# A change to a kernel

A Trainium2 kernel in raw Bass. Each change is traced through the code before it is run; then its result is given, and at the end why.

## The inputs

From the reference program:

~~~python
kernel_name = 'mk_pixart_resid_d1_seqx_r4_2f8f26'
~~~

The reference program's inputs, by name, type and shape:

~~~text
x: float32 [2, 1024, 256]
ctx_1024: float32 [2, 154, 256]
condB_tau: float32 [2]
fside_BxS2_0: float32 [2, 154]
L0_xcond_Wq: float32 [256, 256]
L0_xcond_bq: float32 [256]
L0_xcond_Wk: float32 [256, 256]
L0_xcond_bk: float32 [256]
L0_xcond_Wv: float32 [256, 256]
L0_xcond_bv: float32 [256]
L0_xcond_Wo: float32 [256, 256]
L0_xcond_bo: float32 [256]
L0_ffn_router_w: float32 [256, 8]
L0_ffn_router_b: float32 [8]
L0_ffn_w1: float32 [8, 256, 2048]
L0_ffn_b1: float32 [8, 2048]
L0_ffn_w2: float32 [8, 1024, 256]
L0_ffn_b2: float32 [8, 256]
~~~

## The kernel

This version passes the check below. Parts that the changes do not touch are left out, as marked.

~~~python
from contextlib import ExitStack
import numpy as np
import concourse.bass as bass
from concourse import mybir
ALU = mybir.AluOpType
ACT = mybir.ActivationFunctionType
AX_X = mybir.AxisListType.X
F32 = mybir.dt.float32
BF16 = mybir.dt.bfloat16
I32 = mybir.dt.int32
U32 = mybir.dt.uint32
P = 128
BATCH, SEQ, DIM = 2, 1024, 256
HEADS, HDIM = 16, 16
CTX = 154
CTX_PAD = 160
HEAD_ROWS = 128
REST = CTX - HEAD_ROWS
EXPERTS, HIDDEN = 8, 1024
EPS = 1e-5
SCALE = HDIM ** -0.5
TOKENS = BATCH * SEQ
TILES = TOKENS // P
CHUNK = 512
CHUNKS = TOKENS // CHUNK
CHUNKS_LAST = CHUNKS - 1
TPC = CHUNK // P
KD = DIM // P
GROUPS = HEADS // 4
SLOT_TILES = TOKENS // P + EXPERTS - 1
QUARTERS = 4
HQ = HIDDEN // QUARTERS
KH = HQ // P
HIDDEN_BLOCKS = 2 * KH
BANK = 512
Q_PARTS = (0, 0, 0, 1, 1, 2)
K_PARTS = (0, 1, 2, 0, 1, 0)
SPLIT = len(Q_PARTS) * HDIM
STACK = SPLIT + 3
STACK_T = STACK + 3
HEADS_PER_BANK = BANK // CTX
HALF_BANKS = -(-(HEADS // KD) // HEADS_PER_BANK)
SCORE_BANKS = KD * HALF_BANKS
UNITS_PER_GROUP = 5
UNITS = GROUPS * UNITS_PER_GROUP
EXPERT_W = KD * 2 * HQ + KH * DIM
EARLY_EXPERTS = 2
MAX_AT = 0
UNIT_AT = 5
OUT_PERIOD = 4
TURN_O, NORMALISE, TURN_ON, COPY_ON, PROJECT, RESIDUAL, NORM2, TURN_X2, COPY_X2, ROUTE, LOGITS = 2, 3, 4, 5, 5, 6, 8, 10, 11, 12, 13
STATS1_AT = {2: (-1, 1), 3: (0, 2)}
NORM1_AT = {2: (-1, 5), 3: (0, 6)}
Q_AT = {1: (-1, 2), 2: (-1, 11), 3: (0, 9)}
TURN_X, PROJECT_0, PROJECT_1, LESS_HIGH_0, LESS_HIGH_1, LESS_MID_0, LESS_MID_1 = 0, 2, 4, 5, 6, 8, 9
HALF = HEADS // KD
PAIRS = len(Q_PARTS)
PROBS = 6
WARM_UPS = 20
GATHERS = 4
RING = 3
ROUND_AT = 1.5 * 2.0 ** 30
MAX_TILES = TOKENS // P
ARGMAX_AT = {0: (CHUNKS_LAST, 2), 1: (CHUNKS_LAST, 6)}
RANK_AT = {0: (CHUNKS_LAST, 3), 1: (CHUNKS_LAST, 7)}
PLACE_AT = {0: (CHUNKS_LAST, 4), 1: (CHUNKS_LAST, 8)}
def constants():
    p = np.arange(P)
    parts = {
        "ident": np.eye(P),
        "upper": (p[:, None] < p[None, :]) * 1.0,
        "minus_lane": np.tile(-p, (P, 1)),
        "first_expert": np.tile(EXPERTS - np.arange(EXPERTS), (P, 1)),
        "room_rounded": np.tile(ROUND_AT + P * p, (P, 1)),
        "token_number": P * np.arange(TILES)[None, :] + p[:, None] + 1,
        "slot_start": np.tile(P * np.arange(SLOT_TILES), (P, 1)),
        "room_start": np.tile(TOKENS * np.arange(EXPERTS), (P, 1)),
        "of_expert": (p[:, None] // MAX_TILES == np.arange(EXPERTS)[None, :]) * 1.0,
        "within_room": P * (p % MAX_TILES)[:, None],
        "one8": np.ones((P, EXPERTS)),
        "spare_row": 1 + TOKENS + np.stack([np.tile(p[:, None], (1, SLOT_TILES)),
# ... lines 82 to 86 left out
        spans[name] = (at, at + a.shape[1])
        at += a.shape[1]
    return np.concatenate([np.asarray(a, np.float32) for a in parts.values()], axis=1), spans
CONSTANTS, SPANS = constants()
def build(nc, x, ctx_t, tau, delta, wq, bq, wk, bk, wv, bv, wo, bo, rw, rb, weights, b1, b2, const, ones, minus_ones, out,
          q_parts, k_parts, d_parts, rows):
    ctx = ExitStack()
    early = ExitStack()
    with ctx:
        def sb(name, shape, dt=F32, stack=ctx):
            return stack.enter_context(nc.sbuf_tensor(name, shape, dt))
        def bank(name):
            return ctx.enter_context(nc.psum_tensor(name, [P, BANK], F32))
        def sem(name):
            return ctx.enter_context(nc.semaphore(name))
        consts = sb("consts", [P, CONSTANTS.shape[1]])
        slot_row = sb("slot_row", [P, 2, SLOT_TILES], U32)
        tile_expert = sb("tile_expert", [1, SLOT_TILES], I32)
        def const_of(name):
            return consts[:, SPANS[name][0]:SPANS[name][1]]
        ident = const_of("ident")
        ident_b = sb("ident_b", [P, P], BF16)[:, :]
        b1_sb = sb("b1_sb", [P, QUARTERS * EXPERTS, HIDDEN_BLOCKS])
        sb("first_experts", [P, EARLY_EXPERTS * EXPERT_W], stack=early)
        q_stack = sb("q_stack", [P, 3, HEADS, CHUNK], BF16, early)
        xn = sb("xn", [P, 2, TPC, DIM], stack=early)
        xn_t = sb("xn_t", [P, KD, CHUNK], stack=early)
        q_split = sb("q_split", [P, 2, KD, 3, CHUNK], BF16, early)
        k_stack = sb("k_stack", [P, BATCH, HEADS, CTX_PAD], BF16, early)
        wq_by_digit = sb("wq_by_digit", [P, KD, DIM], stack=early)
        minus_ident_b = sb("minus_ident_b", [P, P], BF16, early)
        row_max = sb("row_max", [P, 2, TPC, HEADS], stack=early)
        max_rest = sb("max_rest", [P, TPC, HEADS], stack=early)
        max_split = sb("max_split", [P, TPC, 3, HEADS], BF16, early)
        max_t = sb("max_t", [P, 2, CHUNK], BF16, early)
        v_main = sb("v_main", [P, BATCH, HEADS, 32], stack=early)
        v_rest = sb("v_rest", [P, BATCH, GROUPS, 4, 32], stack=early)
        x_sb = sb("x_sb", [P, TILES, DIM], stack=early)
        row_buf = sb("row_buf", [P, TPC, 2 * DIM], stack=early)
        bo_sb = sb("bo_sb", [P, DIM], stack=early)
        wo_sb = sb("wo_sb", [P, KD, DIM], stack=early)
        rw_sb = sb("rw_sb", [P, KD, EXPERTS], stack=early)
        rb_sb = sb("rb_sb", [P, EXPERTS], stack=early)
        bq_sb = sb("bq_sb", [P, KD], stack=early)
        bk_sb = sb("bk_sb", [P, KD], stack=early)
        bv_sb = sb("bv_sb", [P, DIM], stack=early)
        tau_sb = sb("tau_sb", [P, BATCH], stack=early)
        stats1 = sb("stats1", [P, TILES, 6], stack=early)
        mv1 = sb("mv1", [P, TILES, 2], stack=early)
        var1 = sb("var1", [P, TILES], stack=early)
        rstd1 = sb("rstd1", [P, TILES], stack=early)
        stats2 = sb("stats2", [P, TILES, 6], stack=early)
        mv2 = sb("mv2", [P, TILES, 2], stack=early)
        var2 = sb("var2", [P, TILES], stack=early)
        rstd2 = sb("rstd2", [P, TILES], stack=early)
        warm = sb("warm", [P, CHUNK], BF16, early)
        minus_half = sb("minus_half", [P, TPC], stack=early)
        logits = sb("logits", [P, TILES, EXPERTS], stack=early)
        upper_b = sb("upper_b", [P, P], BF16, early)
        ones_b = sb("ones_b", [P, P], BF16, early)
        setup = early.enter_context(ExitStack())
        q_rest = sb("q_rest", [P, KD, CHUNK], stack=setup)
        wq_sb = sb("wq_sb", [P, KD, DIM], stack=setup)
        wk_sb = sb("wk_sb", [P, KD, DIM], stack=setup)
        wk_by_digit = sb("wk_by_digit", [P, KD, DIM], stack=setup)
        wv_sb = sb("wv_sb", [P, KD, DIM], stack=setup)
        v_tmp = sb("v_tmp", [P, BATCH, 2, DIM], stack=setup)
        ctx_sb = sb("ctx_sb", [P, KD, BATCH, CTX_PAD], stack=setup)
        k_full = sb("k_full", [P, BATCH, KD, CTX_PAD], stack=setup)
        k_rest = sb("k_rest", [P, BATCH, KD, CTX_PAD], stack=setup)
        k_split = sb("k_split", [P, BATCH, KD, 3, CTX_PAD], BF16, setup)
        delta_sb = sb("delta_sb", [BATCH, CTX], stack=setup)
        delta_rest = sb("delta_rest", [BATCH, CTX], stack=setup)
        delta_split = sb("delta_split", [BATCH, 3, CTX], BF16, setup)
        setup.close()
        probs = sb("probs", [P, PROBS, CHUNK], stack=early)
        attn_t = sb("attn_t", [P, 2, GROUPS, CHUNK], stack=early)
        inverse = sb("inverse", [P, TPC, HEADS], stack=early)
        attn = sb("attn", [P, TPC, DIM], stack=early)
# ... lines 166 to 170 left out
        before = sb("before", [P, CHUNKS, EXPERTS], BF16, early)
# ... lines 172 to 201 left out
        banks = [bank(f"bank{n}") for n in range(8)]
        score_ps, st_ps, o_ps, work_ps = banks[0:2], banks[2:4], banks[4:6], banks[6:8]
        h_ps, y_ps, xin_ps = banks[0:3], banks[3:6], banks[6:8]
        s_ident = sem("s_ident")
# ... lines 206 to 266 left out
        max_done = sem("max_done")
# ... lines 268 to 280 left out
        logits_ready = sem("logits_ready")
        logits_done = sem("logits_done")
# ... lines 283 to 285 left out
        rank_read = sem("rank_read")
# ... lines 287 to 304 left out
        def stack_slot(c):
            return (c + 2) % 3
        def route_due(c, i, table):
            return [chunk for chunk, at in table.items() if (c, i) == at]
        def out_ps(t):
            n = t % TPC if t >= TILES - TPC else 0
            return (work_ps, score_ps, st_ps, o_ps)[n]
        def slot_used(sem_of, engine, n, j):
            if j < RING:
                back = j + SLOT_TILES - max(i for i in range(SLOT_TILES) if i % RING == j)
            else:
                back = RING
            if not isinstance(n, int) or n >= back:
                engine.wait_ge(sem_of, n - back + 1)
        STEPS = SCORE_BANKS * TPC
        SCHEDULE = [(c, i) for c in range(-1, CHUNKS) for i in range(STEPS)] + [(CHUNKS, 0), (CHUNKS, 1)]
        def due(c, i, step):
            chunk, n = divmod(STEPS * (c - 1) + i - step, STEPS)
            return [TPC * chunk + n // OUT_PERIOD] if 0 <= chunk < CHUNKS - 1 and n in range(0, TPC * OUT_PERIOD, OUT_PERIOD) else []
        def score_bank(c, i):
            return (score_ps + st_ps)[i % 4] if c == 0 else score_ps[i % 2]
        def unit_due(c, i, lag):
            chunk, unit = divmod(STEPS * c + i - UNIT_AT - lag, STEPS)
            return [(chunk, unit)] if 0 <= chunk < CHUNKS and unit < UNITS else []
        def q_due(c, i, step):
            return [chunk for chunk, at in Q_AT.items() if STEPS * c + i == STEPS * at[0] + at[1] + step]
        def ln_due(c, i, table):
            return [chunk for chunk, at in table.items() if (c, i) == at]
        def q_ps(c):
            return o_ps if c == 2 else work_ps
        def stack_at(h):
            return KD * (h % HALF) + h // HALF
        def score_step(i):
            bank_of, t = divmod(i, TPC)
            m, n = divmod(bank_of, HALF_BANKS)
            first = HEADS_PER_BANK * n
            return t, m, first, min(HEADS_PER_BANK, HALF - first)
        def by_digit(w, m):
            return w[:, :, P * m:P * (m + 1)].rearrange("p k (h d) -> p k d h", d=HDIM)
        @block.sync
        def _(sp):
            def load_x(c):
                sp.dma_start(x_sb[:, TPC * c:TPC * (c + 1), :],
                             x[CHUNK * c:CHUNK * (c + 1), :].rearrange("(t p) d -> p t d", p=P)).then_inc(s_x[c], 16)
            load_x(0)
            sp.dma_start(wk_sb[:, :, :], wk.rearrange("(k p) n -> p k n", p=P)).then_inc(s_k_inputs, 16)
# ... lines 351 to 357 left out
            def q_rows(c, n):
                return q_stack[n:SPLIT:PAIRS, stack_slot(c), :, :]
            def load_first_q(m):
                for n, part in enumerate(Q_PARTS):
                    if part == 0:
                        continue
                    if n == Q_PARTS.index(1):
                        sp.wait_ge(first_mid, m + 1)
                    if n == Q_PARTS.index(2):
                        sp.wait_ge(first_low, m + 1)
                    sp.dma_start(q_rows(0, n)[:, m::KD, :], q_split[:, 0, m, part, :]).then_inc(first_q_loaded[m], 16)
            def load_q(c):
                if c >= 3:
                    sp.wait_ge(st_ready, UNITS * (c - 2))
                for n, part in enumerate(Q_PARTS):
                    if n == 0:
                        sp.wait_ge(q_high, KD * (c + 1))
                    if n == Q_PARTS.index(1):
                        sp.wait_ge(q_mid, KD * c)
                    if n == Q_PARTS.index(2):
                        sp.wait_ge(q_low, KD * c)
                    sp.dma_start(q_rows(c, n), q_split[:, c % 2, :, part, :]).then_inc(q_loaded[c], 16)
            def load_k(b):
                sp.wait_ge(k_split_done, b + 1)
                for n, part in enumerate(K_PARTS):
                    sp.dma_start(k_stack[n:SPLIT:PAIRS, b, :, 0:CTX], k_split[:, b, :, part, 0:CTX]).then_inc(k_loaded[b], 16)
            def load_d(b):
                src = d_parts[b].rearrange("w (o s) -> w o s", o=1).to_broadcast([3, HEADS, CTX])
                sp.dma_start(k_stack[SPLIT:STACK, b, :, 0:CTX], src).then_inc(k_loaded[b], 16)
            def store_rows(t):
                sp.wait_ge(ln2_done, t + 1)
                sp.dma_start(rows[P * t:P * (t + 1), :], row_buf[:, t % TPC, :]).then_inc(rows_stored[t % TPC], 16)
            def load_experts(q, first, last):
                for e in range(first, last):
                    sp.dma_start(w_sb[:, (q % 2) * EXPERTS + e, :], weights[q, :, e, :]).then_inc(s_quarter[q], 16)
# ... lines 393 to 445 left out
        def _(pool):
            pool.memset(row_buf[:, 0, :], 0.0).then_inc(pool_ready, 1)
            pool.memset(minus_half[:, :], -0.5).then_inc(pool_ready, 1)
            pool.memset(k_stack[0:STACK, :, :, CTX:CTX_PAD], 0.0).then_inc(pool_ready, 1)
            pool.memset(v_main[:, :, :, :], 0.0).then_inc(pool_ready, 1)
            pool.memset(v_rest[:, :, :, :, :], 0.0).then_inc(pool_ready, 1)
            def power(var, rstd, mv, t0, n, signal):
                pool.tensor_scalar(var[:, t0:t0 + n], mv[:, t0:t0 + n, 1], EPS, None, ALU.add).then_inc(pool_step, 1)
                count[0] += 1
                pool.wait_ge(pool_step, count[0])
                pool.tensor_tensor(rstd[:, t0:t0 + n], var[:, t0:t0 + n], minus_half[:, 0:n],
                                   ALU.pow).then_inc(signal, 1)
            count = [0]
            def power1(c):
                pool.wait_ge(ln1_stats, c + 1)
                if c == 0:
                    pool.wait_ge(pool_ready, 2)
                power(var1, rstd1, mv1, TPC * c, TPC, rstd1_done)
            def add_bo(c):
                pool.wait_ge(ln1_done, c + 1)
                if c == 0:
                    pool.wait_ge(s_out_weights, 64)
                at = x_sb[:, TPC * c:TPC * (c + 1), :]
                pool.tensor_tensor(at, at, bo_sb[:, :].rearrange("p (o n) -> p o n", o=1).to_broadcast([P, TPC, DIM]),
                                   ALU.add).then_inc(x_biased, 1)
            def power2(t):
                pool.wait_ge(ln2_stats, t + 1)
                power(var2, rstd2, mv2, t, 1, rstd2_done)
            def load_ones(c, signal):
                pool.dma_start(q_stack[SPLIT:STACK, stack_slot(c), :, :].rearrange("p h s -> p (h s)"), ones).then_inc(signal, 16)
# ... lines 476 to 499 left out
            def split_k1(out, *ins):
                pool.wait_ge(k1_step, split_k1.done)
                split_k1.done += 1
                if len(ins) == 1:
                    return pool.tensor_copy(out, ins[0])
                return pool.tensor_tensor(out, ins[0], ins[1], ALU.subtract)
# ... lines 506 to 529 left out
            def gather(j):
                if j >= GATHERS:
                    pool.wait_ge(xin_ready, j - GATHERS + 1)
                    pool.wait_ge(y_started, j - GATHERS + 1)
                pool.indirect_dma_start(slot_in[:, j % GATHERS, :], None, rows,
                                        bass.IndirectOffsetOnAxis(slot_row[:, 0, j:j + 1], 0)).then_inc(gathered[j % GATHERS], 16)
            for j in range(GATHERS):
                gather(j)
            pool.wait_ge(s_biases, 32)
            for j in range(SLOT_TILES):
                expert = pool.value_load(tile_expert[0:1, j:j + 1], min_val=0, max_val=EXPERTS - 1)
                pool.wait_ge(gathered[j % GATHERS], 16 * (j // GATHERS + 1))
                pool.tensor_tensor(y_acc[:, j, :], slot_in[:, j % GATHERS, DIM:2 * DIM],
                                   b2_sb[:, bass.ds(expert, 1), :].rearrange("p o n -> p (o n)"),
                                   ALU.add).then_inc(y_started, 1)
                if j + GATHERS < SLOT_TILES:
                    gather(j + GATHERS)
            for j in range(SLOT_TILES):
                pool.wait_ge(y_added, SLOT_TILES * (QUARTERS - 1) + j + 1)
                pool.indirect_dma_start(out, bass.IndirectOffsetOnAxis(slot_row[:, 1, j:j + 1], 0), y_acc[:, j, :],
                                        None).then_inc(s_out, 16)
            pool.wait_ge(s_out, 16 * SLOT_TILES)
        @block.tensor
        def _(pe):
            pe.wait_ge(warm_ready, 1)
            for _ in range(WARM_UPS):
                pe.matmul(st_ps[0][:, :], warm[:, 0:P], warm[:, :], start=True, stop=True)
            def turn_x(c):
                pe.wait_ge(ln1_done, c + 1)
                if c == 1:
                    pe.wait_ge(q_rest_done, KD)
                if c == 2:
                    pe.wait_ge(k_full_done, KD)
                if c == 3:
                    pe.wait_ge(q_low, KD)
                    pe.wait_ge(mt_copied, 1)
                for k in range(KD):
                    for t in range(TPC):
                        ins = pe.transpose(q_ps(c)[k][:, P * t:P * (t + 1)], xn[:, c % 2, t, P * k:P * (k + 1)], ident)
                    ins.then_inc(xt_ready, 1)
            def project_q(c, m):
                pe.wait_ge(xt_copied, KD * (c + 1))
                if c == 0:
                    pe.wait_ge(wq_ready, KD)
                for k in range(KD):
                    ins = pe.matmul(q_ps(c)[m][:, :], wq_by_digit[:, k, P * m:P * (m + 1)], xn_t[:, k, :],
                                    start=(k == 0), stop=(k == KD - 1))
                ins.then_inc(q_ready, 1)
            def less(c, m, part):
                if part == 0:
                    pe.wait_ge(q_high, KD * c + m + 1)
                    pe.wait_ge(minus_ready, 1)
                else:
                    pe.wait_ge(q_mid, KD * (c - 1) + m + 1)
                pe.matmul(q_ps(c)[m][:, :], minus_ident_b[:, :], q_split[:, c % 2, m, part, :], start=False, stop=True,
                          skip_group_check=True).then_inc(q_less, 1)
            def scores(c, i):
                n = STEPS * c + i
                if n == 0:
                    pe.wait_ge(pool_ready, 5)
# ... lines 590 to 600 left out
                if c == 0 and n >= 4:
                    pe.wait_ge(max_done, n - 3)
                if c > 0:
                    pe.wait_ge(max_done, n - 1)
                t, m, first, heads = score_step(i)
                for n in range(heads):
                    at = KD * (first + n) + m
                    ins = pe.matmul(score_bank(c, i)[:, CTX * n:CTX * (n + 1)],
                                    q_stack[0:STACK, stack_slot(c), at, P * t:P * (t + 1)],
                                    k_stack[0:STACK, c // 2, at, 0:CTX], start=True, stop=True)
                ins.then_inc(score_ready, 1)
            def turn_max(c):
                pe.wait_ge(max_parts, c + 1)
                pe.wait_ge(ident_ready, 1)
                if c >= 2:
                    pe.wait_ge(x2t_copied, TPC * (c - 1))
                pe.wait_ge(q_low, KD * (CHUNKS - 1 if c >= 1 else 1))
                turned = work_ps[1][0:3 * HEADS, 0:CHUNK // 2].bitcast(BF16)
                for t in range(TPC):
                    ins = pe.transpose(turned[:, P * t:P * (t + 1)],
                                       max_split[:, t, :, :].rearrange("p w h -> p (w h)"), ident_b)
                ins.then_inc(mt_ready, 1)
            def scores_t(c, u):
# ... lines 624 to 632 left out
                if j < 0:
                    for j in range(4):
                        ins = pe.matmul(st_ps[n % 2][32 * j:32 * j + 32, :],
                                        k_stack[0:STACK_T, c // 2, stack_at(4 * g + j), HEAD_ROWS:CTX_PAD],
                                        q_stack[0:STACK_T, stack_slot(c), stack_at(4 * g + j), :], start=True, stop=True)
                else:
                    ins = pe.matmul(st_ps[n % 2][:, :], k_stack[0:STACK_T, c // 2, stack_at(4 * g + j), 0:HEAD_ROWS],
                                    q_stack[0:STACK_T, stack_slot(c), stack_at(4 * g + j), :], start=True, stop=True)
                ins.then_inc(st_ready, 1)
            def values_rest(c, g):
                group = GROUPS * c + g
                pe.wait_ge(probs_ready, UNITS_PER_GROUP * group + 1)
                if group == 0:
                    pe.wait_ge(q_low, KD * 2)
                if group >= 2:
                    pe.wait_ge(o_copied, group - 1)
                pe.matmul(o_ps[group % 2][:, :], v_rest[:, c // 2, g, :, :].rearrange("p j n -> p (j n)"),
                          probs[:, UNITS_PER_GROUP * group % PROBS, :], start=True, stop=False,
                          skip_group_check=True).then_inc(pv_done, 1)
            def values(c, g):
                group = GROUPS * c + g
                n = UNITS_PER_GROUP * group + 1
                pe.wait_ge(probs_ready, n + 4)
                for j in range(4):
                    pe.matmul(o_ps[group % 2][32 * j:32 * j + 32, :], v_main[:, c // 2, 4 * g + j, :],
                              probs[:, (n + j) % PROBS, :], start=False, stop=True,
                              skip_group_check=True).then_inc(pv_done, 1)
            def rank(c, ps):
                pe.wait_ge(onehot_done, c + 1)
                pe.wait_ge(before_done, c + 1)
                if c == 0:
                    pe.wait_ge(max_done, STEPS * CHUNKS)
                if c == 1:
                    pe.wait_ge(rank_read, 1)
                if c == 2:
                    pe.wait_ge(on_ready, TILES)
                def all_tiles(ap, n):
                    return ap.rearrange("p (o e) -> p o e", o=1).to_broadcast([P, n, EXPERTS])
                ranks = ps[:, 0:TPC * EXPERTS]
                if c == CHUNKS - 1:
                    totals = ps[:, TPC * EXPERTS:(TPC + 1) * EXPERTS]
                    pe.matmul(totals, ones_b[:, :], before[:, c, :], start=True, stop=False)
                    for t in range(TPC):
                        pe.matmul(totals, ones_b[:, :], onehot_b[:, TPC * c + t, :], start=False, stop=(t == TPC - 1))
                pe.matmul(ranks, upper_b[:, :], onehot_b[:, TPC * c:TPC * (c + 1), :].rearrange("p t e -> p (t e)"),
                          start=True, stop=False)
                for t in range(TPC - 1):
                    pe.matmul(ranks[:, EXPERTS * (t + 1):].rearrange("p (t e) -> p t e", e=EXPERTS), ones_b[:, :],
                              all_tiles(onehot_b[:, TPC * c + t, :], TPC - 1 - t), start=False, stop=False)
                pe.matmul(ranks.rearrange("p (t e) -> p t e", e=EXPERTS), ones_b[:, :], all_tiles(before[:, c, :], TPC),
                          start=False, stop=True).then_inc(rank_ready, 1)
            def collect(first, last, ps, signal):
                for t in range(first, last):
                    pe.wait_ge(hots_done, t + 1)
                    ins = pe.matmul(ps[:, 0:P], room_hot[:, t, :], token_at[:, t, :], start=(t == first), stop=(t == last - 1))
                ins.then_inc(signal, 1)
            def turn_o(t):
# ... lines 690 to 695 left out
                if c == CHUNKS - 1:
                    pe.wait_ge(rank_read, CHUNKS - 2)
                    pe.wait_ge(max_done, STEPS * CHUNKS)
                    pe.wait_ge(probs_ready, UNITS * CHUNKS)
                pe.wait_ge(q_low, KD * (CHUNKS - 1))
# ... lines 701 to 704 left out
            def turn_on(t):
                pe.wait_ge(on_ready, t + 1)
                if t > 0 and t % TPC == 0:
                    pe.wait_ge(x2t_copied, t)
                elif t % TPC >= 2 and t < TILES - TPC:
                    pe.wait_ge(x2t_copied, t - 1)
                pe.wait_ge(mt_copied, min(t // TPC + 2, CHUNKS))
                for k in range(KD):
                    ins = pe.transpose(out_ps(t)[1][:, P * k:P * (k + 1)], attn[:, t % TPC, P * k:P * (k + 1)], ident)
                ins.then_inc(on_turned, 1)
            def project_out(t):
                pe.wait_ge(on_copied, t + 1)
                if t % TPC >= 2 and t < TILES - TPC:
                    pe.wait_ge(logits_done, t - 1)
                if t == TILES - 1:
                    pe.wait_ge(rank_read, CHUNKS - 1)
                if t == 0:
                    pe.wait_ge(s_out_weights, 64)
                for k in range(KD):
                    ins = pe.matmul(out_ps(t)[0][:, 0:DIM], attn_nt[:, t % TPC, k, :], wo_sb[:, k, :],
                                    start=(k == 0), stop=(k == KD - 1))
                ins.then_inc(proj_ready, 1)
            def turn_x2(t):
                pe.wait_ge(ln2_done, t + 1)
                if t % TPC < TPC - 1 and t < TILES - TPC:
                    pe.wait_ge(on_copied, t + 2)
                if t == TILES - 1:
                    pe.wait_ge(first_copied, 1)
                for k in range(KD):
                    ins = pe.transpose(out_ps(t)[1][:, P * k:P * (k + 1)], row_buf[:, t % TPC, P * k:P * (k + 1)], ident)
                ins.then_inc(x2t_ready, 1)
            def route(t):
# ... lines 737 to 747 left out
                ins.then_inc(logits_ready, 1)
            def project_k(b, ps):
                for m in range(KD):
                    for k in range(KD):
                        ins = pe.matmul(ps[m][:, 0:CTX_PAD], wk_by_digit[:, k, P * m:P * (m + 1)], ctx_sb[:, k, b, :],
                                        start=(k == 0), stop=(k == KD - 1))
                    ins.then_inc(k_ready, 1)
            pe.wait_ge(wk_ready, KD)
            project_k(0, score_ps)
            pe.wait_ge(s_ident, 16)
            turn_x(0)
            for m in range(KD):
                project_q(0, m)
            project_k(1, o_ps)
            pe.wait_ge(s_v_inputs, 32)
            for b in range(BATCH):
                for k in range(KD):
                    ins = pe.matmul(st_ps[b][:, 0:DIM], ctx_sb[:, k, b, 0:HEAD_ROWS], wv_sb[:, k, :],
                                    start=(k == 0), stop=(k == KD - 1))
                for j in range(4):
                    for k in range(KD):
                        ins = pe.matmul(st_ps[b][32 * j:32 * j + 32, DIM:2 * DIM], ctx_sb[:, k, b, HEAD_ROWS:CTX_PAD],
                                        wv_sb[:, k, :], start=(k == 0), stop=(k == KD - 1))
                ins.then_inc(v_ready, 1)
            pe.wait_ge(k_split_done, 1)
            for c, i in SCHEDULE:
                for at, do in ((TURN_X, turn_x), (PROJECT_0, lambda chunk: project_q(chunk, 0)),
                               (PROJECT_1, lambda chunk: project_q(chunk, 1)),
                               (LESS_HIGH_0, lambda chunk: less(chunk, 0, 0)), (LESS_HIGH_1, lambda chunk: less(chunk, 1, 0)),
                               (LESS_MID_0, lambda chunk: less(chunk, 0, 1)), (LESS_MID_1, lambda chunk: less(chunk, 1, 1))):
                    for chunk in q_due(c, i, at):
                        do(chunk)
                if c + 1 < CHUNKS:
                    scores(c + 1, i)
                for chunk, unit in unit_due(c, i, 0):
                    scores_t(chunk, unit)
                for chunk, unit in unit_due(c, i, 1):
                    if unit % UNITS_PER_GROUP == 0:
                        values_rest(chunk, unit // UNITS_PER_GROUP)
                    if unit % UNITS_PER_GROUP == UNITS_PER_GROUP - 1:
                        values(chunk, unit // UNITS_PER_GROUP)
                for chunk in route_due(c, i, RANK_AT):
                    rank(chunk, score_ps[0])
                if 0 <= c < CHUNKS and i == MAX_AT:
                    turn_max(c)
                for at, step in ((ROUTE, route), (TURN_O, turn_o), (PROJECT, project_out), (TURN_X2, turn_x2),
                                 (TURN_ON, turn_on)):
                    for t in due(c, i, at):
                        step(t)
            for step in (turn_o, turn_on):
                for t in range(TILES - TPC, TILES):
                    step(t)
            for t in range(TILES - TPC, TILES):
                if t == TILES - 1:
                    rank(CHUNKS - 2, out_ps(t)[0])
                project_out(t)
            pe.wait_ge(on_copied, TILES)
            collect(0, TILES - TPC, out_ps(TILES - 1)[1], first_ready)
            for step in (turn_x2, route):
                for t in range(TILES - TPC, TILES):
                    step(t)
            rank(CHUNKS - 1, score_ps[0])
            collect(TILES - TPC, TILES, work_ps[1], rest_ready)
            pe.wait_ge(rooms_done, 2)
            pe.matmul(st_ps[0][:, 0:SLOT_TILES], room_tokens[:, :], room_to_slot[:, :], start=True,
                      stop=True).then_inc(info_ready, 1)
            experts = [None] * SLOT_TILES
            def load_expert(j):
                experts[j] = pe.value_load(tile_expert[0:1, j:j + 1], min_val=0, max_val=EXPERTS - 1)
            def turn_in(j):
                pe.wait_ge(gathered[j % GATHERS], 16 * (j // GATHERS + 1))
                if j >= 2:
                    pe.wait_ge(xin_copied, j - 1)
                for k in range(KD):
                    ins = pe.transpose(xin_ps[j % 2][:, P * k:P * (k + 1)], slot_in[:, j % GATHERS, P * k:P * (k + 1)], ident)
                ins.then_inc(xin_ready, 1)
            def up(n, j):
                slot_used(biased, pe, n, j)
                pe.wait_ge(w1_moved, n + 1)
                for m in range(HIDDEN_BLOCKS):
                    for k in range(KD):
                        ins = pe.matmul(h_ps[j % RING][:, P * m:P * (m + 1)], w1_now[:, j % RING, k, P * m:P * (m + 1)],
                                        slot_xt[:, j, k, :], start=(k == 0), stop=(k == KD - 1))
                ins.then_inc(h_ready, 1)
            def down(n, j, buffer):
                slot_used(y_added, pe, n, j)
                pe.wait_ge(u_ready, n + 1)
                for k in range(KH):
                    at = KD * 2 * HQ + k * DIM
                    ins = pe.matmul(y_ps[j % RING][:, 0:DIM], act_ut[:, j % RING, k, :],
                                    w_sb[:, bass.ds(buffer + experts[j], 1), at:at + DIM].rearrange("p o n -> p (o n)"),
                                    start=(k == 0), stop=(k == KH - 1))
                ins.then_inc(y_ready, 1)
# ... lines 841 to 864 left out
        def _(act):
            def copy_xt(c):
                for k in range(KD):
                    act.wait_ge(xt_ready, KD * c + k + 1)
                    if c >= 1 and k == 0:
                        act.wait_ge(q_ready, KD * c)
                    act.activation(xn_t[:, k, :], q_ps(c)[k][:, :], ACT.Copy).then_inc(xt_copied, 1)
            def q_part(c, m, part):
                return act.activation(q_split[:, c % 2, m, part, :], q_ps(c)[m][:, :], ACT.Identity, bias=bq_sb[:, m:m + 1])
            def q_highs(c, m):
                act.wait_ge(q_ready, KD * c + m + 1)
                if c == 0:
                    act.wait_ge(s_q_bias, 16)
                if c == 2:
                    act.wait_ge(first_q_loaded[m], 16 * PAIRS)
                if c == 3:
                    act.wait_ge(q_loaded[1], 16 * PAIRS)
                q_part(c, m, 0).then_inc(q_high, 1)
            def q_mids(c, m):
                act.wait_ge(q_less, 2 * KD * (c - 1) + m + 1)
                q_part(c, m, 1).then_inc(q_mid, 1)
            def q_lows(c, m):
                act.wait_ge(q_less, 2 * KD * (c - 1) + KD + m + 1)
                q_part(c, m, 2).then_inc(q_low, 1)
            def load_first_high(m):
                act.wait_ge(q_high, m + 1)
                for n, part in enumerate(Q_PARTS):
                    if part == 0:
                        act.dma_start(q_stack[n:SPLIT:PAIRS, stack_slot(0), m::KD, :],
                                      q_split[:, 0, m, 0, :]).then_inc(first_q_loaded[m], 16)
            def copy_max(c):
                act.wait_ge(mt_ready, c + 1)
                if c >= 2:
                    act.wait_ge(max_loaded, 16 * (c - 1))
                act.activation(max_t[0:3 * HEADS, c % 2, :], work_ps[1][0:3 * HEADS, 0:CHUNK // 2].bitcast(BF16),
                               ACT.Copy).then_inc(mt_copied, 1)
            def load_max(c):
                act.wait_ge(mt_copied, c + 1)
                act.dma_start(q_stack[STACK:STACK_T, stack_slot(c), :, :],
                              max_t[0:3 * HEADS, c % 2, :]).then_inc(max_loaded, 16)
            def exps(c, u):
                n = UNITS * c + u
                act.wait_ge(st_ready, n + 1)
                if n >= PROBS:
                    act.wait_ge(pv_done, n - PROBS + 1)
                act.activation(probs[:, n % PROBS, :], st_ps[n % 2][:, :], ACT.Exp, scale=SCALE).then_inc(probs_ready, 1)
            def copy_o(c, g):
                group = GROUPS * c + g
                act.wait_ge(pv_done, UNITS_PER_GROUP * (group + 1))
                if c >= 2:
                    act.wait_ge(o_turned, TPC * (c - 1))
                act.activation(attn_t[:, c % 2, g, :], o_ps[group % 2][:, :], ACT.Copy).then_inc(o_copied, 1)
            def copy_on(t):
                act.wait_ge(on_turned, t + 1)
                if t >= TPC:
                    act.wait_ge(proj_ready, t - TPC + 1)
                act.activation(attn_nt[:, t % TPC, :, :].rearrange("p k n -> p (k n)"), out_ps(t)[1][:, 0:DIM],
                               ACT.Copy).then_inc(on_copied, 1)
            def copy_x2(t):
                act.wait_ge(x2t_ready, t + 1)
                if t >= TPC:
                    act.wait_ge(logits_ready, t - TPC + 1)
                act.activation(x2n_t[:, t % TPC, :, :].rearrange("p k n -> p (k n)"), out_ps(t)[1][:, 0:DIM],
                               ACT.Copy).then_inc(x2t_copied, 1)
# ... lines 929 to 942 left out
            for b in range(BATCH):
                act.wait_ge(v_ready, b + 1)
                act.activation(v_tmp[:, b, :, :].rearrange("p w n -> p (w n)"), st_ps[b][:, :],
                               ACT.Copy).then_inc(v_copied, 1)
            for c, i in SCHEDULE:
                for t in due(c, i, COPY_ON):
                    copy_on(t)
                for t in due(c, i, COPY_X2):
                    copy_x2(t)
                if 0 <= c < CHUNKS and i == MAX_AT + 1:
                    copy_max(c)
                    load_max(c)
                for at, do in ((TURN_X, copy_xt), (PROJECT_0, lambda chunk: q_highs(chunk, 0)),
                               (PROJECT_1, lambda chunk: q_highs(chunk, 1)),
                               (LESS_HIGH_0, lambda chunk: q_mids(chunk, 0)), (LESS_HIGH_1, lambda chunk: q_mids(chunk, 1)),
                               (LESS_MID_0, lambda chunk: q_lows(chunk, 0)), (LESS_MID_1, lambda chunk: q_lows(chunk, 1))):
                    for chunk in q_due(c, i, at):
                        do(chunk)
                for chunk, unit in unit_due(c, i, 0):
                    exps(chunk, unit)
                for chunk, unit in unit_due(c, i, 1):
                    if unit % UNITS_PER_GROUP == UNITS_PER_GROUP - 1:
                        copy_o(chunk, unit // UNITS_PER_GROUP)
            for t in range(TILES - TPC, TILES):
                copy_on(t)
            act.wait_ge(first_ready, 1)
            act.activation(first_tokens[:, :], out_ps(TILES - 1)[1][:, 0:P], ACT.Copy).then_inc(first_copied, 1)
            for t in range(TILES - TPC, TILES):
                copy_x2(t)
            def copy_in(j):
                act.wait_ge(xin_ready, j + 1)
                act.activation(slot_xt[:, j, :, :].rearrange("p k n -> p (k n)"), xin_ps[j % 2][:, 0:DIM],
                               ACT.Copy).then_inc(xin_copied, 1)
            def move_w1(n, j, buffer):
                slot_used(h_ready, act, n, j)
                act.activation(w1_now[:, j % RING, :, :].rearrange("p k n -> p (k n)"),
                               w_sb[:, bass.ds(buffer + experts[j], 1), 0:KD * 2 * HQ].rearrange("p o n -> p (o n)"),
                               ACT.Copy).then_inc(w1_moved, 1)
            def gates(n, j):
                slot_used(u_ready, act, n, j)
                act.wait_ge(biased, n + 1)
                act.activation(gate[:, j % RING, :, :], hidden[:, j % RING, KH:2 * KH, :], ACT.Sigmoid).then_inc(gate_ready, 1)
            def load_expert(j):
                experts[j] = act.value_load(tile_expert[0:1, j:j + 1], min_val=0, max_val=EXPERTS - 1)
            experts = [None] * SLOT_TILES
# ... lines 988 to 1015 left out
        def _(dve):
            count = [0]
            def step(ins):
                ins.then_inc(dve_step, 1)
                count[0] += 1
            def settle():
                dve.wait_ge(dve_step, count[0])
            def split3(full, rest, high, mid, low, signal):
                settle()
                step(dve.tensor_copy(high, full))
                settle()
                step(dve.tensor_tensor(rest, full, high, ALU.subtract))
                settle()
                step(dve.tensor_copy(mid, rest))
                settle()
                dve.tensor_tensor(low, rest, mid, ALU.subtract).then_inc(signal, 1)
            def stats1_of(c):
                dve.wait_ge(s_x[c], 16)
                for t in range(TPC * c, TPC * (c + 1)):
                    step(dve.bn_stats(stats1[:, t, :], x_sb[:, t, :]))
                settle()
                for t in range(TPC * c, TPC * (c + 1)):
                    ins = dve.bn_aggr(mv1[:, t, :], stats1[:, t, :])
                ins.then_inc(ln1_stats, 1)
            def norm1(c):
                dve.wait_ge(rstd1_done, c + 1)
                if c >= 2:
                    dve.wait_ge(xt_ready, KD * (c - 1))
                for t in range(TPC):
                    n = TPC * c + t
                    ins = dve.tensor_scalar(xn[:, c % 2, t, :], x_sb[:, n, :], mv1[:, n, 0:1], rstd1[:, n:n + 1],
                                            ALU.subtract, ALU.mult)
                ins.then_inc(ln1_done, 1)
            def rest_of_first_q(m):
                dve.wait_ge(q_high, m + 1)
                dve.scalar_tensor_tensor(q_rest[:, m, :], work_ps[m][:, :], bq_sb[:, m:m + 1], q_split[:, 0, m, 0, :],
                                         ALU.add, ALU.subtract).then_inc(q_rest_done, 1)
                dve.wait_ge(q_rest_done, m + 1)
                dve.tensor_copy(q_split[:, 0, m, 1, :], q_rest[:, m, :]).then_inc(first_mid, 1)
                dve.wait_ge(first_mid, m + 1)
                dve.tensor_tensor(q_split[:, 0, m, 2, :], q_rest[:, m, :], q_split[:, 0, m, 1, :],
                                  ALU.subtract).then_inc(first_low, 1)
            def scale_k(b, ps):
                for m in range(KD):
                    dve.wait_ge(k_ready, KD * b + m + 1)
                    ins = dve.tensor_scalar(k_full[:, b, m, :], ps[m][:, 0:CTX_PAD], bk_sb[:, m:m + 1], tau_sb[:, b:b + 1],
                                            ALU.add, ALU.mult)
                    if b == 0:
                        step(ins)
                    else:
                        ins.then_inc(k_full_done, 1)
            def split_k0():
                split3(k_full[:, 0, :, :], k_rest[:, 0, :, :], k_split[:, 0, :, 0, :], k_split[:, 0, :, 1, :],
                       k_split[:, 0, :, 2, :], k_split_done)
            dve.memset(warm[:, :], 0.0).then_inc(warm_ready, 1)
            stats1_of(0)
            dve.wait_ge(s_delta, 16)
# ... lines 1073 to 1075 left out
            dve.wait_ge(s_k_bias, 32)
            scale_k(0, score_ps)
            split_k0()
            stats1_of(1)
# ... lines 1080 to 1092 left out
            def maxes(c, i):
                n = STEPS * c + i
                t, m, first, k = score_step(i)
                dve.wait_ge(score_ready, n + 1)
                dve.tensor_reduce(row_max[:, c % 2, t, KD * first + m:KD * (first + k):KD],
                                  score_bank(c, i)[:, 0:k * CTX].rearrange("p (h s) -> p h s", s=CTX), AX_X,
                                  ALU.max).then_inc(max_done, 1)
            def split_max(c):
                dve.wait_ge(max_done, STEPS * (c + 1))
                if c >= 1:
                    dve.wait_ge(mt_ready, c)
                split3(row_max[:, c % 2, :, :], max_rest[:, :, :], max_split[:, :, 0, :], max_split[:, :, 1, :],
                       max_split[:, :, 2, :], max_parts)
            def normalise(t):
                dve.wait_ge(o_turned, t + 1)
                o = out_ps(t)[0][:, :].rearrange("p (h n) -> p h n", n=32)
                step(dve.reciprocal(inverse[:, t % TPC, :], o[:, :, HDIM]))
                settle()
                if t >= TPC:
                    dve.wait_ge(on_turned, t - TPC + 1)
                dve.tensor_tensor(attn[:, t % TPC, :].rearrange("p (h d) -> p h d", d=HDIM), o[:, :, 0:HDIM],
                                  inverse[:, t % TPC, :].rearrange("p (h o) -> p h o", o=1).to_broadcast([P, HEADS, HDIM]),
                                  ALU.mult).then_inc(on_ready, 1)
            def residual(t):
                dve.wait_ge(proj_ready, t + 1)
                if t == 0:
                    dve.wait_ge(zeros_stored, 16)
                dve.wait_ge(x_biased, t // TPC + 1)
                if t >= TPC:
                    dve.wait_ge(rows_stored[t % TPC], 16 * (t // TPC))
                    dve.wait_ge(x2t_ready, t - TPC + 1)
                dve.tensor_tensor(row_buf[:, t % TPC, DIM:2 * DIM], out_ps(t)[0][:, 0:DIM], x_sb[:, t, :],
                                  ALU.add).then_inc(x2_done, 1)
            def stats2_of(t):
                dve.wait_ge(x2_done, t + 1)
                step(dve.bn_stats(stats2[:, t, :], row_buf[:, t % TPC, DIM:2 * DIM]))
                settle()
                dve.bn_aggr(mv2[:, t, :], stats2[:, t, :]).then_inc(ln2_stats, 1)
            def norm2(t):
                dve.wait_ge(rstd2_done, t + 1)
                dve.tensor_scalar(row_buf[:, t % TPC, 0:DIM], row_buf[:, t % TPC, DIM:2 * DIM], mv2[:, t, 0:1],
                                  rstd2[:, t:t + 1], ALU.subtract, ALU.mult).then_inc(ln2_done, 1)
            def logits_of(t):
                dve.wait_ge(logits_ready, t + 1)
                if t == 0:
                    dve.wait_ge(s_out_weights, 64)
                dve.tensor_tensor(logits[:, t, :], out_ps(t)[0][:, 0:EXPERTS], rb_sb[:, :], ALU.add).then_inc(logits_done, 1)
            def wide_e(ap):
                return ap.rearrange("p (t o) -> p t o", o=1).to_broadcast([P, TPC, EXPERTS])
            def row_e(ap):
                return ap.rearrange("p (o e) -> p o e", o=1).to_broadcast([P, TPC, EXPERTS])
# ... lines 1144 to 1156 left out
            def count_before(c):
                dve.wait_ge(onehot_done, c)
                step(dve.tensor_reduce(chunk_count[:, :], onehot_b[:, TPC * (c - 1):TPC * c, :].rearrange("p t e -> p e t"),
                                       AX_X, ALU.add))
                settle()
                if c == 1:
                    dve.wait_ge(before_done, 1)
                dve.tensor_tensor(before[:, c, :], before[:, c - 1, :], chunk_count[:, :], ALU.add).then_inc(before_done, 1)
            def place_of(c, ps):
                at = slice(TPC * c, TPC * (c + 1))
                dve.wait_ge(rank_ready, c + 1)
                dve.tensor_tensor(place[:, :, :], ps[:, 0:TPC * EXPERTS].rearrange("p (t e) -> p t e", e=EXPERTS),
                                  onehot_b[:, at, :], ALU.mult).then_inc(rank_read, 1)
                dve.wait_ge(rank_read, c + 1)
                step(dve.tensor_reduce(slot[:, at], place[:, :, :], AX_X, ALU.add))
                settle()
                step(dve.tensor_scalar(room[:, at], slot[:, at], -(P - 1) / 2, ROUND_AT, ALU.add, ALU.add))
                settle()
                step(dve.scalar_tensor_tensor(slot_lane[:, at], room[:, at], ROUND_AT, slot[:, at], ALU.subtract, ALU.subtract))
            def hots_of(c):
                settle()
                for t in range(TPC * c, TPC * (c + 1)):
                    dve.tensor_scalar(room_hot[:, t, :], const_of("room_rounded"), room[:, t:t + 1], None, ALU.is_equal)
                    dve.tensor_scalar(token_at[:, t, :], const_of("minus_lane"), slot_lane[:, t:t + 1],
                                      const_of("token_number")[:, t:t + 1], ALU.is_equal, ALU.mult).then_inc(hots_done, 1)
# ... lines 1182 to 1251 left out
            def both(ap):
                return ap.rearrange("p (o j) -> p o j", o=1).to_broadcast([P, 2, SLOT_TILES])
# ... lines 1254 to 1263 left out
            def bias(n, j, first):
                slot_used(u_ready, dve, n, j)
                dve.wait_ge(h_ready, n + 1)
                b1_now = b1_sb[:, bass.ds(first + experts[j], 1), :].rearrange("p o (m n) -> p (o m) n", n=1)
                dve.tensor_tensor(hidden[:, j % RING, :, :], h_ps[j % RING][:, :].rearrange("p (m n) -> p m n", n=P),
                                  b1_now.to_broadcast([P, HIDDEN_BLOCKS, P]), ALU.add).then_inc(biased, 1)
            def gated(n, j):
                slot_used(y_ready, dve, n, j)
                dve.wait_ge(gate_ready, n + 1)
                dve.tensor_tensor(act_ut[:, j % RING, :, :], hidden[:, j % RING, 0:KH, :], gate[:, j % RING, :, :],
                                  ALU.mult).then_inc(u_ready, 1)
            def add_y(n, j):
                dve.wait_ge(y_ready, n + 1)
                if isinstance(n, int) and n < SLOT_TILES:
                    dve.wait_ge(y_started, j + 1)
                dve.tensor_tensor(y_acc[:, j, :], y_ps[j % RING][:, 0:DIM], y_acc[:, j, :], ALU.add).then_inc(y_added, 1)
# ... lines 1280 to 1303 left out
def kernel(**inputs):
# ... lines 1305 to 1311 left out
    arrays = {
# ... lines 1313 to 1326 left out
        "minus_ones": np.tile(np.where(np.arange(CTX_PAD) < CTX, -1.0, 0.0).astype(mybir.dt.np(BF16)),
# ... lines 1328 to 1331 left out
    for name, value in arrays.items():
        value = np.ascontiguousarray(value)
        feeds[f"in_{name}_dram"] = value
        args.append(nc.dram_tensor(f"in_{name}_dram", value.shape, mybir.dt.from_np(value.dtype), kind="ExternalInput").ap())
    args.append(nc.dram_tensor("out_dram", (TOKENS + P * SLOT_TILES, DIM), F32, kind="ExternalOutput").ap())
    args.append(nc.dram_tensor("q_parts", (CHUNKS, DIM, 3, CHUNK), BF16).ap())
    args.append(nc.dram_tensor("k_parts", (BATCH, DIM, 3, CTX_PAD), BF16).ap())
    args.append(nc.dram_tensor("d_parts", (BATCH, 3, CTX), BF16).ap())
    args.append(nc.dram_tensor("rows", (TOKENS + P, 2 * DIM), F32).ap())
# ... lines 1341 to 1344 left out
~~~

## The check

Each version is built for the chip and then run in the instruction-level simulator with its race detector on. The run must end, and the outputs must be finite and agree with the reference within bounds. A version can fail by a data race, a semaphore race, a deadlock, NaN or inf, wrong values, a read of memory that it has not written, or a refusal by the build. The simulator fills memory that was never written with NaN and refuses most reads of bytes that still belong to an earlier tile. The race detector takes semaphore waits and drains, with what follows from them, as order. Queue order serves between TensorE's matmuls and transposes, except in the row-tile case below; on another engine it does not order a compute instruction's write after an earlier compute instruction's read, whatever the distance. It also counts as data races, when nothing orders them, two engines on one PSUM bank and 32-partition quadrant, reads included; two matmuls from different row tiles of one tiling mode into one bank and quadrant; and two Pool instructions in which different Q7 cores both read or both write the same 16 partitions, the cores being counted from each operand's start partition. A wait on an engine's compute instruction covers its earlier compute instructions. Most reads of SBUF or PSUM bytes last written under another tensor's name are refused, padding included.

## Change 1, to the kernel above

~~~diff
--- before.py
+++ after.py
@@ -57,6 +57,8 @@
 PAIRS = len(Q_PARTS)
 PROBS = 6
 WARM_UPS = 20
+BUSY_BEFORE_O, BUSY_BEFORE_FIRST, BUSY_BEFORE_RANK = 5, 8, 4
+BUSY_BEFORE_REST, BUSY_BEFORE_ROOMS, BUSY_BEFORE_FFN = 6, 3, 18
 GATHERS = 4
 RING = 3
 ROUND_AT = 1.5 * 2.0 ** 30
@@ -105,6 +107,7 @@
         def const_of(name):
             return consts[:, SPANS[name][0]:SPANS[name][1]]
         ident = const_of("ident")
+        warm = sb("warm", [P, CHUNK], BF16)
         ident_b = sb("ident_b", [P, P], BF16)[:, :]
         b1_sb = sb("b1_sb", [P, QUARTERS * EXPERTS, HIDDEN_BLOCKS])
         sb("first_experts", [P, EARLY_EXPERTS * EXPERT_W], stack=early)
@@ -139,7 +142,7 @@
         mv2 = sb("mv2", [P, TILES, 2], stack=early)
         var2 = sb("var2", [P, TILES], stack=early)
         rstd2 = sb("rstd2", [P, TILES], stack=early)
-        warm = sb("warm", [P, CHUNK], BF16, early)
+        sigmoid_of = sb("sigmoid_of", [P, 1], stack=early)
         minus_half = sb("minus_half", [P, TPC], stack=early)
         logits = sb("logits", [P, TILES, EXPERTS], stack=early)
         upper_b = sb("upper_b", [P, P], BF16, early)
@@ -551,9 +554,11 @@
             pool.wait_ge(s_out, 16 * SLOT_TILES)
         @block.tensor
         def _(pe):
+            def keep_busy(n, ps):
+                for _ in range(n):
+                    pe.matmul(ps[:, :], warm[:, 0:P], warm[:, :], start=True, stop=True)
             pe.wait_ge(warm_ready, 1)
-            for _ in range(WARM_UPS):
-                pe.matmul(st_ps[0][:, :], warm[:, 0:P], warm[:, :], start=True, stop=True)
+            keep_busy(WARM_UPS, st_ps[0])
             def turn_x(c):
                 pe.wait_ge(ln1_done, c + 1)
                 if c == 1:
@@ -794,6 +799,9 @@
                                  (TURN_ON, turn_on)):
                     for t in due(c, i, at):
                         step(t)
+            pe.wait_ge(max_done, STEPS * CHUNKS)
+            pe.wait_ge(rank_read, CHUNKS - 2)
+            keep_busy(BUSY_BEFORE_O, score_ps[1])
             for step in (turn_o, turn_on):
                 for t in range(TILES - TPC, TILES):
                     step(t)
@@ -802,15 +810,20 @@
                     rank(CHUNKS - 2, out_ps(t)[0])
                 project_out(t)
             pe.wait_ge(on_copied, TILES)
+            keep_busy(BUSY_BEFORE_FIRST, score_ps[1])
             collect(0, TILES - TPC, out_ps(TILES - 1)[1], first_ready)
             for step in (turn_x2, route):
                 for t in range(TILES - TPC, TILES):
                     step(t)
+            keep_busy(BUSY_BEFORE_RANK, o_ps[1])
             rank(CHUNKS - 1, score_ps[0])
+            keep_busy(BUSY_BEFORE_REST, o_ps[1])
             collect(TILES - TPC, TILES, work_ps[1], rest_ready)
+            keep_busy(BUSY_BEFORE_ROOMS, o_ps[1])
             pe.wait_ge(rooms_done, 2)
             pe.matmul(st_ps[0][:, 0:SLOT_TILES], room_tokens[:, :], room_to_slot[:, :], start=True,
                       stop=True).then_inc(info_ready, 1)
+            keep_busy(BUSY_BEFORE_FFN, o_ps[1])
             experts = [None] * SLOT_TILES
             def load_expert(j):
                 experts[j] = pe.value_load(tile_expert[0:1, j:j + 1], min_val=0, max_val=EXPERTS - 1)
@@ -963,6 +976,7 @@
                 for chunk, unit in unit_due(c, i, 1):
                     if unit % UNITS_PER_GROUP == UNITS_PER_GROUP - 1:
                         copy_o(chunk, unit // UNITS_PER_GROUP)
+            act.activation(sigmoid_of[:, :], minus_half[:, 0:1], ACT.Sigmoid)
             for t in range(TILES - TPC, TILES):
                 copy_on(t)
             act.wait_ge(first_ready, 1)
~~~

### Trace

1. The diff, in order.
   - Six counts are added: 5, 8, 4, 6, 3, 18.
   - `warm` ([P,512] BF16, 1024 bytes per partition) moves from the `early` stack to `ctx`, before `ident_b`.
   - `sigmoid_of` ([P,1] F32) takes the old place of `warm`, between `rstd2` and `minus_half`.
   - The warm-up loop becomes `keep_busy(n, ps)`, and its first use stays on `st_ps[0]`.
   - After SCHEDULE, PE waits for `max_done` and `rank_read`, then runs 5 matmuls into `score_ps[1]`.
   - After `on_copied` >= TILES, PE runs 8 more into `score_ps[1]`.
   - Runs of 4, 6, 3 and 18 go into `o_ps[1]` around the last rank, the collect and the room matmul.
   - ACT gains a Sigmoid from `minus_half[:, 0:1]` to `sigmoid_of`.

2. Banks. `score_ps` is banks 0 and 1, `st_ps` 2 and 3, `o_ps` 4 and 5, `work_ps` 6 and 7. So `score_ps[1]` is bank 1 and `o_ps[1]` is bank 5. In the last phase `h_ps` is banks 0 to 2, `y_ps` 3 to 5 and `xin_ps` 6 and 7, so bank 5 is also `y_ps[2]`. `out_ps(12)` to `out_ps(15)` are `work_ps`, `score_ps`, `st_ps` and `o_ps`.

3. Is `keep_busy` legal? The stationary operand is 128x128 bf16, the moving one 128x512, and the output 512 fp32, which is 2 KiB. The Trainium skill's PSUM page limits one matmul output to one bank, and this fills exactly one. All 128 rows are used, so no smaller row tile appears. `dve.memset(warm[:, :], 0.0).then_inc(warm_ready, 1)` writes the operand, and `pe.wait_ge(warm_ready, 1)` stands before the first use and covers every later one on PE. The values are zeros, so no NaN arises.

4. Does `warm` survive to the last run? It was in `early`, whose bytes the FFN buffers take over. In `ctx` it lives to the end of the kernel, so the 18 matmuls before the FFN still read the memset's bytes under the same name.

5. Space. The peak while `early` is open grows only by `sigmoid_of`, since `warm` merely changes stack. After `early` the FFN phase carries 1024 more bytes. Its named buffers come to about 96 KiB of `w_sb`, 23 of `y_acc`, 23 of `slot_xt`, 12 of `w1_now`, 8 of `slot_in`, 8 of `b2_sb` and some 12 for hidden, gate and `act_ut`, near 190 KiB with constants, against about 208 usable. Some shapes are in lines left out, but the growth is small.

6. Addresses. The base of `early` rises by 1024, and so does the base of the buffers that follow it. Early buffers after the old `warm` (`minus_half`, `logits`, `upper_b`, `probs` and so on) fall about 1 KiB relative to the FFN buffers. `w_sb` covers `first_experts` 12, `q_stack` 48, `xn` 8, `xn_t` 4, `q_split` 12, `k_stack` 10 and `wq_by_digit` 2 KiB: exactly 96 KiB, all before the old `warm`. Its overlaps therefore stay as they were. The allocation and some load waits of the other late buffers are left out, so nothing printed shows a new conflict there.

7. First run, 5 matmuls into bank 1. Could DVE still be reading a score there? `maxes` increments `max_done` once per step, and `pe.wait_ge(max_done, STEPS * CHUNKS)` covers every read. `rank` 0 and 1 use `score_ps[0]`, bank 0, and `rank_read` >= 2 covers their readers in `place_of`.

8. Can the hoisted waits deadlock? `scores(c + 1, i)` issues chunk 3 in the trip c = 2, and `rank` 0 and 1 are issued at (3,3) and (3,7). All producers on PE precede the waits. `due` accepts only chunks 0 to 2, so the next PE step is `turn_o(12)`, whose printed part waits for the same two values. Nothing new is required.

9. Second run, 8 matmuls into bank 1. `turn_on(13)` wrote `out_ps(13)[1]`, bank 1, and `copy_on(13)` reads it on ACT. `pe.wait_ge(on_copied, TILES)` demands all 16 copies, so that read is over. The next user, `turn_x2(13)`, is later on PE, and `copy_x2(13)` waits for `x2t_ready` >= 14. `residual(13)` and `normalise(13)` read bank 0. The bank carries no open sum that `start=True` could clear.

10. Run of 4 into bank 5. Earlier users of it are `collect(0, 12, out_ps(15)[1])`, read by ACT into `first_tokens`, and `turn_x2(15)`, read by `copy_x2(15)`. The first read closes with `pe.wait_ge(first_copied, 1)` in `turn_x2(15)`. The second: `route(15)` precedes this run and consumes `x2n_t`, which only `copy_x2(15)` fills. Its body is left out; the dependency itself needs a wait for `x2t_copied` 16. Once met on PE, it also covers the bank read.

11. Runs of 6, 3 and 18 into bank 5. Rank 3 uses bank 0, the second `collect` bank 7, and the room matmul bank 2. The printed ACT and DVE code has no reader of bank 5 here. The next writer is `down` into `y_ps[2]`, on PE after all of them; `add_y` reads only after `y_ready`. The skill's PSUM page says matmuls complete in program order, so the dummy writes cannot land over real `y` results, and `start=(k == 0)` resets the bits.

12. Is `rank(3)`'s sum disturbed by the dummies? Its group opens and closes in bank 0, and the dummies stand outside it. Each `collect` is likewise unbroken.

13. Sigmoid operands. `minus_half` is written by Pool's second memset. ACT has no direct wait on `pool_ready`. The chain exists: `power1(0)` waits for `pool_ready` >= 2, signals `rstd1_done`, `norm1(0)` signals `ln1_done`, `turn_x(0)` signals `xt_ready`, and `copy_xt(0)` on ACT waits for it long before. Pool's `power2` only reads `minus_half`, and these two engines' reads of this SBUF buffer do not conflict.

14. Are those bytes reused too early? `power2(15)` still needs `minus_half`, and it depends on `project_out(15)`, hence `on_copied` 16, which ACT signals after the Sigmoid. A later writer that waits for final tiles is therefore ordered behind the Sigmoid as well. `sigmoid_of` has no reader, so no unwritten read follows. Sigmoid is already used by `gates`, and -0.5 gives a finite result.

15. Weighing. No fault shows in the printed lines. The riskiest new access is the first `keep_busy(..., o_ps[1])` against ACT's read in `copy_x2(15)`, closed by the wait that `route(15)` needs for `x2n_t`. For bank 1 the closing line is `pe.wait_ge(on_copied, TILES)`. The remaining doubt is the changed overlap of late buffers in omitted lines. The forecast is a pass.

Verdict before the run: it passes the check (chance of passing: 86 in 100).

### Result

The version passed the check. It also gave the right result on a Trainium2 chip.

## Why change 1 passed

A near version failed with a data race:

~~~text
PsumBankConflict: PSUM bank conflict (core 0): DVE READ(bank4) and the earlier PE WRITE(bank4) both use PSUM bank 4, partitions 0-31, and nothing orders them: the earlier instruction is PE instruction #824 and engine DVE is only synchronized with PE instructions through #820.
Prior Instruction I-2264 :  PE Matmult out=[dt.float32@bank4_set:[[512, 128], [1, 512]]] in=[dt.bfloat16@warm_set:[[512, 128], [1, 512]], dt.bfloat16@warm_set:[[512, 128], [1, 128]]] start_tensor_calc=True stop_tensor_calc=True tile_size=(128, 128) tile_position=(0, 0) 
[cut]
~~~

From that version to this one:

~~~diff
--- before.py
+++ after.py
@@ -108,4 +108,5 @@
             return consts[:, SPANS[name][0]:SPANS[name][1]]
         ident = const_of("ident")
+        warm = sb("warm", [P, CHUNK], BF16)
         ident_b = sb("ident_b", [P, P], BF16)[:, :]
         b1_sb = sb("b1_sb", [P, QUARTERS * EXPERTS, HIDDEN_BLOCKS])
@@ -142,5 +143,4 @@
         var2 = sb("var2", [P, TILES], stack=early)
         rstd2 = sb("rstd2", [P, TILES], stack=early)
-        warm = sb("warm", [P, CHUNK], BF16, early)
         sigmoid_of = sb("sigmoid_of", [P, 1], stack=early)
         minus_half = sb("minus_half", [P, TPC], stack=early)
@@ -816,5 +816,5 @@
                 for t in range(TILES - TPC, TILES):
                     step(t)
-            keep_busy(BUSY_BEFORE_RANK, o_ps[0])
+            keep_busy(BUSY_BEFORE_RANK, o_ps[1])
             rank(CHUNKS - 1, score_ps[0])
             keep_busy(BUSY_BEFORE_REST, o_ps[1])
~~~

The easiest place to break was the run just after `route(15)`. `out_ps(15)` is `o_ps`, so `logits_of(15)` reads `out_ps(t)[0]`, bank 4, on DVE, behind only `dve.wait_ge(logits_ready, t + 1)`. That wait covers `route(15)`, not matmuls issued after it. The passing line `keep_busy(BUSY_BEFORE_RANK, o_ps[1])` writes bank 5, where the printed code shows no DVE reader at that point. ACT's `copy_x2(15)` reads bank 5 earlier; the copy feeds the `x2n_t` that `route(15)` uses, though route's wait is left out.

The near version differs here by `o_ps[0]`. Its message names a DVE read of bank 4 against PE #824, a matmul from `warm`, with DVE synchronized through #820. The gap of four equals `BUSY_BEFORE_RANK`; #820 is likely the last instruction of `route(15)`, and the read likely that of `logits_of`.

The deciding rule comes from the message and from the Trainium skill's PSUM page: two engines on one bank and quadrant need an order, and the chip raises a collision when both access it at the same time. By the code the dummies could also overwrite the logits with zeros before the read. The near version on a chip: not run.

The trace in hindsight. Steps 10 and 11 decided it: bank 5 has no open reader when the dummies start, and its next writer is `down` on PE. The trace did not mention bank 4's logits read, since this version's runs avoid it.

Step 10 is false in "Earlier users of it are `collect(0, 12, out_ps(15)[1])`... and `turn_x2(15)`": `turn_on(15)` also wrote bank 5, read by `copy_on(15)` and closed by `pe.wait_ge(on_copied, TILES)`, and `values_rest` and `values` used it before that.

Step 10 leaned on the left-out wait in `route`, and steps 5 and 6 on left-out allocations. The pass settles these doubts for the check, and the right result on the chip agrees.

To carry over. When filler matmuls are put between a producer and another engine's read, check that their PSUM bank has no pending reader: a wait on the producer's semaphore does not order matmuls issued after it.
